# A change to a kernel

A Trainium2 kernel in raw Bass. Each change is traced through the code before it is run; then its result is given, and at the end why.

## The inputs

From the reference program:

~~~python
kernel_name = 'mk_macaron_d2_jaxref_r8_3252b5'
~~~

The reference program's inputs, by name, type and shape:

~~~text
L0_attn_x: float32 [16, 256, 128]
L0_attn_w_qkv: float32 [384, 128]
L0_attn_w_gated: float32 [128, 128]
L0_attn_w_proj: float32 [128, 128]
L0_attn_gn_weight: float32 [128]
L0_attn_gn_bias: float32 [128]
L0_ffn_rW1: float32 [128, 512]
L0_ffn_rb1: float32 [512]
L0_ffn_rW2: float32 [512, 512]
L0_ffn_rb2: float32 [512]
L0_ffn_rW3: float32 [512, 8]
L0_ffn_rb3: float32 [8]
L0_ffn_eW1: float32 [8, 128, 512]
L0_ffn_eb1: float32 [8, 512]
L0_ffn_eW2: float32 [8, 512, 128]
L0_ffn_eb2: float32 [8, 128]
L1_attn_w_qkv: float32 [384, 128]
L1_attn_w_proj: float32 [128, 128]
L1_attn_b_proj: float32 [128]
L1_ffn_wq: float32 [128, 128]
L1_ffn_wk: float32 [128, 128]
L1_ffn_wv: float32 [128, 128]
L1_ffn_wp: float32 [128, 128]
L1_ffn_wo: float32 [128, 128]
L1_ffn_ln1_g: float32 [128]
L1_ffn_ln1_b: float32 [128]
L1_ffn_ln2_g: float32 [128]
L1_ffn_ln2_b: float32 [128]
L1_ffn_sel_w: float32 [128, 32]
L1_ffn_keys: float32 [32, 128, 128]
L1_ffn_values: float32 [32, 128, 128]
~~~

## The kernel

This version passes the check below. Parts that the changes do not touch are left out, as marked.

~~~python
from contextlib import ExitStack
import numpy as np
import concourse.bass as bass
from concourse import mybir
F32 = mybir.dt.float32
F32R = mybir.dt.float32r
BF16 = mybir.dt.bfloat16
U32 = mybir.dt.uint32
ALU = mybir.AluOpType
ACT = mybir.ActivationFunctionType
AX = mybir.AxisListType
P = 128
B, T, C = 16, 256, 128
TT = T // P
# ... lines 15 to 17 left out
KH = HID // P
# ... lines 19 to 31 left out
    def bank(self, item, k):
        return self.psum[:, (item[1] * self.per + k) % self.banks, :]
    def done(self, item, k):
        return self.nth(item, k) + self.banks
class Pool_:
# ... lines 37 to 47 left out
    def sem(self, name):
        self.sems.append(self.nc.alloc_semaphore(f"{self.tag}_{name}"))
        return self.sems[-1]
def is_first(s, at=0):
    return isinstance(s, int) and s == at
def within(s, first, last):
    return not isinstance(s, int) or first <= s <= last
def before(item, n=1):
    return (item[0] - n, (item[1] + n) % 2)
def after(item):
    return (item[0] + 1, (item[1] + 1) % 2)
def routed_ffn(nc, tag, x_sb, k, w):
    G, GT, NB = B // 2, 4, 4
    S = E0 * CAP
    CHUNKS = [(first, min(P, S - first)) for first in range(0, S, P)]
    NW, WHOLE, LEFT = len(CHUNKS), S // P, S % P
    XW = NB * CAP
    W = GT * P
    HR, KR = 4, 3
    x_g = x_sb[:, :, :].rearrange("p (g t) c -> p g t c", t=GT)
    with ExitStack() as ctx:
        a = Pool_(nc, ctx, tag)
        xn = a.sb("xn", [P, 2, GT, C])
        stats, mv = a.sb("stats", [P, GT, 6]), a.sb("mv", [P, GT, 2])
        veps, rstd = a.sb("veps", [P, GT]), a.sb("rstd", [P, GT])
        xt = a.sb("xt", [P, W])
        xt_hi, xt_lo = a.sb("xt_hi", [P, W], F32R), a.sb("xt_lo", [P, W], F32R)
        h1 = a.sb("h1", [P, KH, W])
        h1_hi, h1_lo = a.sb("h1_hi", [P, KH, W], F32R), a.sb("h1_lo", [P, KH, W], F32R)
        h2 = a.sb("h2", [P, KH, W])
        lp = a.sb("lp", [P, W])
        lg, ex, sc = [a.sb(n, [P, GT, E0]) for n in ("lg", "ex", "sc")]
        top, den = a.sb("top", [P, GT]), a.sb("den", [P, GT])
        best, left = a.sb("best", [P, GT, 8]), a.sb("left", [P, GT, E0])
        mask = a.sb("mask", [P, GT, E0], BF16)
        off, pos = a.sb("off", [P, GT, E0]), a.sb("pos", [P, GT, E0])
        d = a.sb("d", [P, GT * E0, CAP])
        xd = a.sb("xd", [P, E0, NB, CAP])
        hh = w.shared[:, 0:HR * KH * XW].rearrange("p (e j s) -> p e j s", e=HR, j=KH)
        eot = a.sb("eot", [P, NB, E0, CAP])
        eos, own = a.sb("eos", [P, NB, NW, C]), a.sb("gts", [P, GT, NW, P])
        stack = [k.qs[:, n, :, :].rearrange("p h t -> p (h t)").bitcast(F32) for n in range(2)]
        turned = [half[:, 0:GT * NW * P].rearrange("p (t v c) -> p t v c", t=GT, v=NW) for half in stack]
        gts = [turned[0], own, turned[1]]
        orders = {"ra": [], "rv": [], "ea": [], "ev": []}
        for s in range(G + 3):
            group, q, e = s - 1, (s - 2) // 2, 4 * (s % 2)
            route, given, expert, closed = s < G, 0 <= group < G, 2 <= s < G + 2, s >= 4 and s % 2 == 0
            if s == 0:
                orders["ra"] += [("x", 0), ("h1", (0, 0)), ("h1", (0, 2))]
                orders["rv"] += [("h1", (0, 1)), ("h1", (0, 3))]
            if given:
                orders["rv"].append(("count", group))
            if route:
                orders["ra"] += [("h2", (s, 0)), ("h2", (s, 2))]
                orders["rv"] += [("h2", (s, 1)), ("h2", (s, 3))]
            if s < G - 1:
                orders["ra"].append(("x", s + 1))
            if route:
                orders["ra"].append(("partial", s))
            if s < G - 1:
                orders["ra"] += [("h1", (s + 1, 0)), ("h1", (s + 1, 2))]
                orders["rv"] += [("h1", (s + 1, 1)), ("h1", (s + 1, 3))]
            if route:
                orders["rv"].append(("logits", s))
            for ring, half in (("ea", 0), ("ev", 1)):
                into = orders[ring]
                if closed:
                    into += [("eos", (q - 1, half)), ("eos", (q - 1, 2 + half))]
                if closed and half:
                    into += [("back", (q - 1, 0)), ("back", (q - 1, 1))]
                if given and group % 2:
                    into.append(("slots", (group, half)))
                if expert:
                    into += [("hidden", (q, e + n)) for n in range(4)]
                if given and group % 2 == 0:
                    into.append(("slots", (group, half)))
                if expert:
                    into.append(("out", (q, e // 2 + half)))
                if given:
                    into += [("weights", (group, half)), ("weights", (group, 2 + half))]
        def ring(name):
            taken = a.sem(f"{name}_taken")
            names = {item for item, _ in orders[name]}
            return Bench(a.ps(name, [P, 2, 512]), a.sem(f"{name}_filled"), {item: taken for item in names}, orders[name])
# ... lines 133 to 141 stand in the diff
        @block.sync
        def _(sp):
            if w.load is not None:
                w.load_router(sp)
                w.load_rest(sp)
                w.load(sp)
                w.load_positions(sp)
        @block.tensor
        def _(pe):
            def turn_x(g):
                ra.free(pe, "x", g)
                pe.wait_ge(xn_ready, (g + 1) * GT)
                for t in range(GT):
                    mm = nc.tensor.transpose(ra.bank("x", g)[:, t * P:(t + 1) * P], xn[:, g % 2, t, :], k.ident)
                mm.then_inc(ra.filled, 1)
            def split_product(out, pairs):
                for j, ((w_hi, w_lo), (v_hi, v_lo)) in enumerate(pairs):
                    nc.tensor.matmul(out, w_hi, v_hi, start=(j == 0), stop=False)
                    nc.tensor.matmul(out, w_hi, v_lo, start=False, stop=False)
                    mm = nc.tensor.matmul(out, w_lo, v_hi, start=False, stop=(j == len(pairs) - 1))
                return mm
            def first_layer1(m):
                pair = (m, m + 1)
                if m == 0:
                    ra.done(pe, "x", 0)
                    pe.wait_ge(w.router_lo_ready, 1)
                for n in pair:
                    ROUTE[n].free(pe, "h1", (0, n))
                    chunk = slice(n * P, (n + 1) * P)
                    nc.tensor.matmul(ROUTE[n].bank("h1", (0, n)), w.rw1_hi[:, chunk], xt_hi[:, :], start=True, stop=False)
                    nc.tensor.matmul(ROUTE[n].bank("h1", (0, n)), w.rw1_lo[:, chunk], xt_hi[:, :], start=False, stop=False)
                if m == 0:
                    pe.wait_ge(xt_ready, 1)
                for n in pair:
                    chunk = slice(n * P, (n + 1) * P)
                    nc.tensor.matmul(ROUTE[n].bank("h1", (0, n)), w.rw1_hi[:, chunk], xt_lo[:, :], start=False, stop=True)\
                        .then_inc(ROUTE[n].filled, 1)
            def layer1(g, m):
                if m == 0:
                    pe.wait_ge(xt_ready, g + 1)
                ROUTE[m].free(pe, "h1", (g, m))
                chunk = slice(m * P, (m + 1) * P)
                split_product(ROUTE[m].bank("h1", (g, m)), [((w.rw1_hi[:, chunk], w.rw1_lo[:, chunk]),
                                                             (xt_hi[:, :], xt_lo[:, :]))]).then_inc(ROUTE[m].filled, 1)
            def layer2(g, m):
                ROUTE[m].free(pe, "h2", (g, m))
                chunk = slice(m * P, (m + 1) * P)
                if m == 0:
                    out = ROUTE[0].bank("h2", (g, 0))
                    if g == 0:
                        pe.wait_ge(w.router_lo_ready, 2)
                    for j in range(KH):
                        ROUTE[j].done(pe, "h1", (g, j))
                        nc.tensor.matmul(out, w.rw2_hi[:, j, chunk], h1_hi[:, j, :], start=(j == 0), stop=False)
                        nc.tensor.matmul(out, w.rw2_lo[:, j, chunk], h1_hi[:, j, :], start=False, stop=False)
                    for j in range(KH):
                        pe.wait_ge(h1_ready, g * KH + j + 1)
                        mm = nc.tensor.matmul(out, w.rw2_hi[:, j, chunk], h1_lo[:, j, :], start=False, stop=(j == KH - 1))
                    mm.then_inc(ROUTE[0].filled, 1)
                    return
                split_product(ROUTE[m].bank("h2", (g, m)), [((w.rw2_hi[:, j, chunk], w.rw2_lo[:, j, chunk]),
                                                             (h1_hi[:, j, :], h1_lo[:, j, :])) for j in range(KH)])\
                    .then_inc(ROUTE[m].filled, 1)
            def partial(g):
                ra.free(pe, "partial", g)
                if g == 0:
                    pe.wait_ge(w.rw3_ready, 1)
                for m in range(KH):
                    ROUTE[m].done(pe, "h2", (g, m))
                for j in range(KH):
                    mm = nc.tensor.matmul(ra.bank("partial", g)[j * 32:(j + 1) * 32, :], w.rw3[:, j, :], h2[:, j, :],
                                          start=True, stop=True)
                mm.then_inc(ra.filled, 1)
            def logits(g):
                rv.free(pe, "logits", g)
                ra.done(pe, "partial", g)
                for t in range(GT):
                    mm = nc.tensor.matmul(rv.bank("logits", g)[:, t * E0:(t + 1) * E0], lp[:, t * P:(t + 1) * P], k.gather,
                                          start=True, stop=True)
                mm.then_inc(rv.filled, 1)
            def count(g):
                rv.free(pe, "count", g)
                pe.wait_ge(mask_step, g + 1)
                for t in range(GT):
                    out = rv.bank("count", g)[:, t * E0:(t + 1) * E0]
                    if t % TT:
                        nc.tensor.matmul(out, k.ones_bf, mask[:, t - 1, :], start=True, stop=False)
                    mm = nc.tensor.matmul(out, k.tri_bf, mask[:, t, :], start=(t % TT == 0), stop=True)
                mm.then_inc(rv.filled, 1)
            def slots(g):
                pe.wait_ge(d_ready, g + 1)
                for b in range(2):
                    EXPERT[b].free(pe, "slots", (g, b))
                    for t in range(TT):
                        u = b * TT + t
                        mm = nc.tensor.matmul(EXPERT[b].bank("slots", (g, b))[:, 0:S], xn[:, g % 2, u, :],
                                              d[:, u * E0:(u + 1) * E0, :], start=(t == 0), stop=(t == TT - 1))
                    mm.then_inc(EXPERT[b].filled, 1)
            def hidden(q, e):
                if e == 0:
                    for b in range(2):
                        EXPERT[b].done(pe, "slots", (2 * q + 1, b))
                for half in range(2):
                    EXPERT[half].free(pe, "hidden", (q, e))
                    for n in range(2):
                        j = 2 * half + n
                        mm = nc.tensor.matmul(EXPERT[half].bank("hidden", (q, e))[:, n * XW:(n + 1) * XW],
                                              w.ew1[:, e, j * P:(j + 1) * P], xd[:, e, :, :], start=True, stop=True)
                    mm.then_inc(EXPERT[half].filled, 1)
            def output(q, e):
                home, pair = EXPERT[e // 2 % 2], (q, e // 2)
                if e % 2 == 0:
                    home.free(pe, "out", pair)
                for half in range(2):
                    EXPERT[half].done(pe, "hidden", (q, e))
                for j in range(KH):
                    mm = nc.tensor.matmul(home.bank("out", pair)[:, e % 2 * XW:(e % 2 + 1) * XW], w.ew2[:, e, j, :],
                                          hh[:, e % HR, j, :], start=(j == 0), stop=(j == KH - 1))
                if e % 2:
                    mm.then_inc(home.filled, 1)
            def turn_weights(g):
                pe.wait_ge(g_ready, g + 1)
                for t in range(GT):
                    EXPERT[t % 2].free(pe, "weights", (g, t))
                    whole = d[:, t * E0:(t + 1) * E0, :].rearrange("p e s -> p (e s)")
                    for v, (first, rows) in enumerate(CHUNKS):
                        mm = nc.tensor.transpose(EXPERT[t % 2].bank("weights", (g, t))[0:rows, v * P:(v + 1) * P],
                                                 whole[:, first:first + rows], k.ident)
                    mm.then_inc(EXPERT[t % 2].filled, 1)
            def turn_slots(q):
                ea.done(pe, "out", (q, 2))
                ev.done(pe, "out", (q, 3))
                for b in range(NB):
                    EXPERT[b % 2].free(pe, "eos", (q, b))
                    whole = eot[:, b, :, :].rearrange("p e s -> p (e s)")
                    for v, (first, rows) in enumerate(CHUNKS):
                        mm = nc.tensor.transpose(EXPERT[b % 2].bank("eos", (q, b))[0:rows, v * P:(v + 1) * P],
                                                 whole[:, first:first + rows], k.ident)
                    mm.then_inc(EXPERT[b % 2].filled, 1)
            def back(q, half):
                g = 2 * q + half
                ev.free(pe, "back", (q, half))
                for b in range(2):
# ... lines 285 to 294 stand in the diff
                group, q, e = s - 1, (s - 2) // 2, 4 * (s % 2)
                route, given, expert, closed = s < G, 0 <= group < G, 2 <= s < G + 2, s >= 4 and s % 2 == 0
                if s == 0:
                    turn_x(0)
                    first_layer1(0)
                    first_layer1(2)
                if s == 2:
                    pe.wait_ge(w.experts_loaded, w.experts_count)
                if s % 2:
                    if expert:
                        hidden(q, e)
                        hidden(q, e + 1)
                    if route:
                        layer2(s, 0)
                    if given:
                        count(group)
                    if expert:
                        hidden(q, e + 2)
                        hidden(q, e + 3)
                    if route:
                        layer2(s, 1)
                    if given:
                        slots(group)
                    if expert:
                        output(q, e)
                        output(q, e + 1)
                    if route:
                        layer2(s, 2)
                    if s < G - 1:
                        turn_x(s + 1)
                    if expert:
                        output(q, e + 2)
                    if route:
                        layer2(s, 3)
                    if expert:
                        output(q, e + 3)
                else:
                    if closed:
                        turn_slots(q - 1)
                    if route:
                        layer2(s, 0)
                    if closed:
                        back(q - 1, 0)
                    if given:
                        count(group)
                    if route:
                        layer2(s, 1)
                    if closed:
                        back(q - 1, 1)
                    if given:
                        slots(group)
                    if expert:
                        hidden(q, e)
                        hidden(q, e + 1)
                    if route:
                        layer2(s, 2)
                    if expert:
                        hidden(q, e + 2)
                        hidden(q, e + 3)
                    if route:
                        layer2(s, 3)
                    if s < G - 1:
                        turn_x(s + 1)
                    if expert:
                        for n in range(4):
                            output(q, e + n)
                if route:
                    partial(s)
                if given:
                    turn_weights(group)
                if s < G - 1:
                    for m in range(KH):
                        layer1(s + 1, m)
                if route:
                    logits(s)
        @block.scalar
        def _(act):
            def route_hidden(g, layer, m):
# ... lines 373 to 393 left out
            def slots(g):
                ea.full(act, "slots", (g, 0))
                if g % 2 == 0 and g:
                    ev.full(act, "hidden", (g // 2 - 1, E0 - 1))
# ... lines 398 to 406 left out
            def output(q, p):
                ea.full(act, "out", (q, p))
                if q and p == 0:
                    ev.full(act, "eos", (q - 1, 3))
# ... lines 411 to 415 left out
            def take_weights(g, t):
                ea.full(act, "weights", (g, t))
                if g >= KR:
                    ev.full(act, "back", ((g - KR) // 2, (g - KR) % 2))
                bank = ea.bank("weights", (g, t))
                nc.scalar.activation(gts[g % KR][:, t, 0:WHOLE, :].rearrange("p v c -> p (v c)"), bank[:, 0:WHOLE * P], ACT.Copy)
                nc.scalar.activation(gts[g % KR][0:LEFT, t, WHOLE, :], bank[0:LEFT, WHOLE * P:NW * P], ACT.Copy).then_inc(ea_taken, 1)
            def take_slots(q, b):
                ea.full(act, "eos", (q, b))
                if q:
                    ev.full(act, "back", (q - 1, 1))
                bank = ea.bank("eos", (q, b))
                nc.scalar.activation(eos[:, b, 0:WHOLE, :].rearrange("p v c -> p (v c)"), bank[:, 0:WHOLE * P], ACT.Copy)
                nc.scalar.activation(eos[0:LEFT, b, WHOLE, :], bank[0:LEFT, WHOLE * P:NW * P], ACT.Copy).then_inc(ea_taken, 1)
# ... lines 430 to 495 left out
        def _(dve):
# ... lines 497 to 537 left out
            def softmax_divide(g):
# ... lines 539 to 542 left out
                if g:
                    dve.wait_ge(g_ready, g)
# ... lines 545 to 560 left out
            def mark(g):
                dve.wait_ge(best_step, g * 3 + 3)
                nc.vector.tensor_scalar(mask[:, :, :], left[:, :, :], 0.0, None, ALU.is_lt).then_inc(mask_step, 1)
                dve.wait_ge(mask_step, g + 1)
                nc.vector.tensor_scalar(off[:, :, :], mask[:, :, :], -1000.0, 1000.0, ALU.mult, ALU.add)\
                    .then_inc(off_ready, 1)
            def place(g):
                dve.wait_ge(off_ready, g + 1)
# ... lines 569 to 574 left out
                nc.vector.tensor_tensor(d[:, :, :], k.iota40.unsqueeze(1).to_broadcast([P, GT * E0, CAP]),
                                        pos[:, :, :].rearrange("p t e -> p (t e)").unsqueeze(2)
                                        .to_broadcast([P, GT * E0, CAP]), ALU.is_equal).then_inc(d_ready, 1)
            def slots(g):
                ev.full(dve, "slots", (g, 1))
                if g % 2 == 0 and g:
                    ev.full(dve, "hidden", (g // 2 - 1, E0 - 1))
                nc.vector.tensor_copy(xd[:, :, 2 * (g % 2) + 1, :],
                                      ev.bank("slots", (g, 1))[:, 0:S].rearrange("p (e s) -> p e s", e=E0)).then_inc(ev_taken, 1)
            def hidden(q, e):
                ev.full(dve, "hidden", (q, e))
                for n in range(2):
                    j = 2 + n
                    last = nc.vector.tensor_scalar(hh[:, e % HR, j, :], ev.bank("hidden", (q, e))[:, n * XW:(n + 1) * XW],
                                                   w.eb1[:, e, j:j + 1], 0.0, ALU.add, ALU.max)
                last.then_inc(ev_taken, 1)
            def output(q, p):
                ev.full(dve, "out", (q, p))
                if q and p == 1:
                    ev.full(dve, "eos", (q - 1, 3))
                for n in range(2):
                    e = 2 * p + n
                    last = nc.vector.tensor_scalar(eot[:, :, e, :], ev.bank("out", (q, p))[:, n * XW:(n + 1) * XW]
                                                   .rearrange("p (b s) -> p b s", b=NB), w.eb2[:, e:e + 1], None, ALU.add)
                last.then_inc(ev_taken, 1)
            def take_weights(g, t):
                ev.full(dve, "weights", (g, t))
                if g >= KR:
                    ev.full(dve, "back", ((g - KR) // 2, (g - KR) % 2))
                bank = ev.bank("weights", (g, t))
                nc.vector.tensor_copy(gts[g % KR][:, t, 0:WHOLE, :].rearrange("p v c -> p (v c)"), bank[:, 0:WHOLE * P])
                nc.vector.tensor_copy(gts[g % KR][0:LEFT, t, WHOLE, :], bank[0:LEFT, WHOLE * P:NW * P]).then_inc(ev_taken, 1)
            def take_slots(q, b):
                ev.full(dve, "eos", (q, b))
                bank = ev.bank("eos", (q, b))
                nc.vector.tensor_copy(eos[:, b, 0:WHOLE, :].rearrange("p v c -> p (v c)"), bank[:, 0:WHOLE * P])
                nc.vector.tensor_copy(eos[0:LEFT, b, WHOLE, :], bank[0:LEFT, WHOLE * P:NW * P]).then_inc(ev_taken, 1)
            def residual(q, half):
                ev.full(dve, "back", (q, half))
                xs = x_g[:, 2 * q + half, :, :].rearrange("p t c -> p (t c)")
                nc.vector.scalar_tensor_tensor(xs, ev.bank("back", (q, half)), 0.5, xs, ALU.mult, ALU.add).then_inc(ev_taken, 1)
# ... lines 616 to 644 left out
                    if expert:
                        hidden(q, e)
                        hidden(q, e + 1)
                    if given:
                        place(group)
                    if s < G - 1:
                        ln_measure(s + 1)
                    if expert:
                        hidden(q, e + 2)
                        hidden(q, e + 3)
                    if route:
                        route_hidden(s, "h2", 1)
                    if given:
                        slots(group)
                    if s < G - 1:
                        ln_apply(s + 1)
                    if route:
                        route_hidden(s, "h2", 3)
                    if expert:
                        output(q, e // 2 + 1)
                else:
                    if closed:
                        residual(q - 1, 0)
                    if s == G + 2:
                        nc.vector.memset(stack[0][32:64, :], 0.0)
                    if given:
                        place(group)
                    if s < G - 1:
                        ln_measure(s + 1)
                    if route:
                        route_hidden(s, "h2", 1)
                    if closed:
                        residual(q - 1, 1)
                    if given:
                        slots(group)
                    if expert:
                        for n in range(4):
                            hidden(q, e + n)
                    if s < G - 1:
                        ln_apply(s + 1)
                    if route:
                        route_hidden(s, "h2", 3)
                    if expert:
                        output(q, e // 2 + 1)
                if given:
                    take_weights(group, 1)
                    take_weights(group, 3)
                if s < G - 1:
                    route_hidden(s + 1, "h1", 1)
                    route_hidden(s + 1, "h1", 3)
                if route:
                    softmax_shift(s)
                if s == 0:
                    dve.wait_ge(w.experts_loaded, w.experts_count)
                    if w.load is not None:
                        w.split_positions(dve)
        @block.gpsimd
        def _(pool):
            def ln_root(g):
                pool.wait_ge(ln_aggr, g + 1)
                nc.gpsimd.tensor_tensor(veps[:, :], mv[:, :, 1], k.eps[:, 0:GT], ALU.add).then_inc(ln_veps, 1)
                pool.wait_ge(ln_veps, g + 1)
                nc.gpsimd.tensor_tensor(rstd[:, :], veps[:, :], k.minus_half[:, 0:GT], ALU.pow).then_inc(ln_rstd, 1)
            def weigh(g):
                EXPERT[1].full(pool, "slots", (g, 1))
                nc.gpsimd.tensor_tensor(d[:, :, :], d[:, :, :], sc[:, :, :].rearrange("p t e -> p (t e)").unsqueeze(2)
                                        .to_broadcast([P, GT * E0, CAP]), ALU.mult).then_inc(g_ready, 1)
            def rest_of_x(g):
                ra.done(pool, "x", g)
                if g:
                    ROUTE[3].full(pool, "h1", (g - 1, 3))
                nc.gpsimd.tensor_tensor(xt_lo[:, :], xt[:, :], xt_hi[:, :], ALU.subtract).then_inc(xt_ready, 1)
            def rest_of_h1(g, m):
                ROUTE[m].done(pool, "h1", (g, m))
                if g:
                    ROUTE[3].full(pool, "h2", (g - 1, 3))
                nc.gpsimd.tensor_tensor(h1_lo[:, m, :], h1[:, m, :], h1_hi[:, m, :], ALU.subtract).then_inc(h1_ready, 1)
            pool.wait_ge(k.loaded, k.loaded_count)
            ln_root(0)
# ... lines 724 to 729 stand in the diff
                if s and s % 2 == 0:
                    weigh(s - 1)
                if s < G - 1:
                    rest_of_x(s + 1)
                if s % 2:
                    weigh(s - 1)
                if s < G - 1:
                    for m in range(KH):
                        rest_of_h1(s + 1, m)
                if s == 1 and w.load is not None:
                    pool.wait_ge(h1_ready, 3 * KH)
                    for n, rows in enumerate((slice(32, 64), slice(64, ROWS))):
                        nc.gpsimd.memset(w.ws[rows, :, :, :].rearrange("p a h t -> p (a h t)"), 0.0).then_inc(w.ws_zeroed, 1)
                        pool.wait_ge(w.ws_zeroed, n + 1)
            pool.wait_ge(g_ready, G)
            if w.load is not None:
                for n, rows in enumerate((slice(32, 64), slice(64, ROWS))):
                    nc.gpsimd.memset(k.ks[rows, :, :, :].rearrange("p a h t -> p (a h t)"), 0.0).then_inc(ks_zeroed, 1)
                    pool.wait_ge(ks_zeroed, n + 1)
            for n, (last, tile, rows) in enumerate((((G // 2 - 2, 1), stack[1], slice(32, 64)), ((G // 2 - 2, 1), stack[1], slice(64, ROWS)),
                                                    ((G // 2 - 1, 0), stack[0], slice(64, ROWS)))):
                EXPERT[1].full(pool, "back", last)
                nc.gpsimd.memset(tile[rows, :], 0.0).then_inc(zeroed, 1)
                pool.wait_ge(zeroed, n + 1)
class Desk:
    def __init__(self, psum, filled, emptied, fills, banks):
        self.psum, self.filled, self.emptied, self.banks = psum, filled, emptied, banks
        self.fills = fills
    def _place(self, it, name):
        s, par = it
        present = [n for n, first in self.fills if within(s, first, first + B - 1)]
        if isinstance(s, int):
            n = sum(1 for u in range(s) for _, first in self.fills if within(u, first, first + B - 1))
            return n + present.index(name), n + present.index(name)
        all_, late = len(self.fills), sum(first for _, first in self.fills)
        at = present.index(name)
        return s * all_ - late + at, (par + 4) * all_ - late + at
    def nth(self, it, name):
        return self._place(it, name)[0] + 1
    def bank(self, it, name):
        return self.psum[:, self._place(it, name)[1] % self.banks, :]
    def done(self, it, name):
        return self.nth(it, name) + self.banks
class Pipeline:
    LAST = B + 2
    @staticmethod
    def start(it):
        return it if within(it[0], 0, B - 1) else None
    @staticmethod
    def prepare(it):
        return before(it) if within(it[0], 1, B) else None
    @staticmethod
    def attend(it):
        return before(it, 2) if within(it[0], 2, B + 1) else None
    @staticmethod
    def finish(it):
        return before(it, 3) if within(it[0], 3, B + 2) else None
    @staticmethod
    def run(eng, step):
        for s in range(Pipeline.LAST + 1):
            step((s, s % 2))
def heads_of(v):
    def at(vm, par, t):
        whole = vm[:, par, t, :, :]
        return bass.AP(whole.tensor, whole.offset, [list(whole.ap[0]), [C + HD, QUAD], [QUAD * HD, H // QUAD], [1, HD]])
    return at(*v)
STACKED = 16 * 2 * len(RUNS)
def slots_of(part, run, each, n):
    return bass.AP(part.tensor, part.offset, [[each, run], [H * n, HD], [1, H * n]])
USED = 6 * HD
BOUNCED, LANDED = 16 * 6, 16 * 2
def write_slots(sp, parts, scratch, bounced):
    slots = scratch.rearrange("u n c t -> u c n t")
    sp.dma_start(slots[0, :, 0:3, :], parts[:, 0, 0, :].unsqueeze(1).to_broadcast([P, 3, T])).then_inc(bounced, 16)
    sp.dma_start(slots[0, :, 3:5, :], parts[:, 1, 0, :].unsqueeze(1).to_broadcast([P, 2, T])).then_inc(bounced, 16)
    sp.dma_start(slots[0, :, 5:6, :], parts[:, 2:3, 0, :]).then_inc(bounced, 16)
    sp.dma_start(slots[1, :, 0:3, :], parts[:, 0:3, 1, :]).then_inc(bounced, 16)
    sp.dma_start(slots[1, :, 3:5, :], parts[:, 0:2, 1, :]).then_inc(bounced, 16)
    sp.dma_start(slots[1, :, 5:6, :], parts[:, 0:1, 1, :]).then_inc(bounced, 16)
class Bench:
    def __init__(self, psum, filled, emptied, order, banks=2):
        self.psum, self.filled, self.emptied, self.order, self.banks = psum, filled, emptied, order, banks
        self.place = {item: n for n, item in enumerate(order)}
        self.turn = {}
        for n, (name, i) in enumerate(order):
            self.turn[name, i] = 1 + sum(1 for other, _ in order[:n] if emptied[other] is emptied[name])
    def bank(self, name, i):
        return self.psum[:, self.place[name, i] % self.banks, :]
# ... lines 818 to 824 left out
def retention(nc, tag, x_sb, k, io):
# ... lines 826 to 828 left out
    with ExitStack() as ctx:
# ... lines 830 to 855 left out
        desk_taken, desk_turned = a.sem("desk_taken"), a.sem("desk_turned")
        emptied = {name: desk_taken for name in ("xt", "o", "gm", "v", "gv", "g")}
        emptied.update(q=desk_turned, k=desk_turned)
        desk = Bench(a.ps("desk", [P, 2, 512]), a.sem("desk_filled"), emptied, order)
        (loaded, vm_zero, ln_stats, ln_aggr, ln_veps, ln_rstd, xn_ready, q_ready, k_ready, part0, rest0,
         part1, parts_ready, bounced, stacked, sd_filled, so_filled, masked, copied, av_done, y_stats, y_aggr, dm_ready,
         qv_ready, y_veps, y_rstd, ga_ready, nb_ready, yn_ready, gated_ready, x_done, gnw_ready) = [a.sem(n) for n in (
             "loaded vm_zero ln_stats ln_aggr ln_veps ln_rstd xn_ready q_ready k_ready part0 rest0 "
             "part1 parts_ready bounced stacked sd_filled so_filled masked copied av_done y_stats y_aggr dm_ready "
             "qv_ready y_veps y_rstd ga_ready nb_ready yn_ready gated_ready x_done gnw_ready").split()]
# ... lines 866 to 872 left out
        def _(sp):
# ... lines 874 to 877 left out
            for i in range(B):
# ... lines 879 to 886 left out
                for u, dst in enumerate((qs, ks)):
# ... lines 888 to 1226 left out
def positions_weights(nc, a, io, w):
    w.selw, w.ln = a.sb("selw", [P, E1]), a.sb("ln", [P, 4])
    w.ws = a.sb("ws", [ROWS, 2, H, C], BF16)
    w.small_loaded, w.small_count = a.sem("small_loaded"), 32
    w.wp_loaded, w.wp_split, w.wp_bounced, w.ws_stacked, w.ws_zeroed = [a.sem(n) for n in (
        "wp_loaded", "wp_split", "wp_bounced", "ws_stacked", "ws_zeroed")]
    scratch = nc.dram_tensor("wp_scratch", (6, P, C), BF16, kind="Internal").ap()
    def load(sp):
# ... lines 1235 to 1242 left out
        for first, run in RUNS:
            for u in range(2):
                sp.dma_start(w.ws[first * HD:(first + run) * HD, u, :, :].rearrange("s h f -> s (h f)"),
# ... lines 1246 to 1248 left out
    def split(dve):
        dve.wait_ge(w.wp_loaded, 16)
        nc.vector.tensor_copy(w.wp_parts[:, 0, :, :], w.wp[:, :, :]).then_inc(w.wp_split, 1)
        dve.wait_ge(w.wp_split, 1)
        nc.vector.tensor_tensor(w.wp_rest[:, :, :], w.wp[:, :, :], w.wp_parts[:, 0, :, :], ALU.subtract)\
            .then_inc(w.wp_split, 1)
        dve.wait_ge(w.wp_split, 2)
        nc.vector.tensor_copy(w.wp_parts[:, 1, :, :], w.wp_rest[:, :, :]).then_inc(w.wp_split, 1)
        dve.wait_ge(w.wp_split, 3)
        nc.vector.tensor_tensor(w.wp_parts[:, 2, :, :], w.wp_rest[:, :, :], w.wp_parts[:, 1, :, :], ALU.subtract)\
            .then_inc(w.wp_split, 1)
    w.load_positions, w.split_positions = load, split
# ... lines 1261 to 1274 left out
class Forerun:
    COUNT = 2
    QK, REST = (14, 27), (17, 29)
    def __init__(self, nc, a, tag, x_sb, k, io, room):
# ... lines 1279 to 1294 left out
        (self.loaded, self.wq_scaled, self.ln_stats, self.ln_aggr, self.ln_veps, self.ln_rstd, self.xn_ready, self.filled, self.taken,
         self.rest0, self.part1, self.parts_ready, self.bounced, self.stacked) = [a.sem(n) for n in (
             "loaded wq_scaled ln_stats ln_aggr ln_veps ln_rstd xn_ready filled taken rest0 part1 parts_ready bounced "
             "stacked").split()]
# ... lines 1299 to 1309 left out
    def read(self, sp, i):
        sp.wait_ge(self.bounced, (i + 1) * BOUNCED)
        for u, dst in enumerate((self.k.qs, self.k.ks)):
# ... lines 1313 to 1402 left out
def plain_attention(nc, tag, x_sb, k, io, begun, lead, room):
    x_b = x_sb[:, :, :].rearrange("p (b t) c -> p b t c", t=TT)
    NS, NB, VB, SB, PB = 16, 3, 4, 2, 3
    SCORES, TURNED = 2 * NS, 3 * NS + 2
    HALF = H // 2
# ... lines 1408 to 1410 left out
    with ExitStack() as ctx:
# ... lines 1412 to 1436 left out
        desk_taken, yn_ready = a.sem("desk_taken"), a.sem("yn_ready")
        emptied = {name: desk_taken for name in ("m0", "m1", "xt", "v", "qk", "yb", "o", "lxt", "lqk", "lv")}
        emptied["yt"] = yn_ready
        desk = Bench(a.ps("desk", [P, 2, 512]), a.sem("desk_filled"), emptied, order)
# ... lines 1441 to 1443 left out
        (loaded, picked, vm_zero, vm_ready, ones_set, ones_copied, third_clear, sr_filled, nm_ready, split, mf_clear, st_filled, pr_ready, av_done, y_copied,
         rz_ready, bias_added, x_done) = [a.sem(n) for n in (
             "loaded picked vm_zero vm_ready ones_set ones_copied third_clear sr_filled nm_ready split mf_clear st_filled pr_ready av_done y_copied "
             "rz_ready bias_added x_done").split()]
        moved = [a.sem(f"moved{n}") for n in range(2)]
# ... lines 1449 to 1456 left out
        def at(s, n, slot, first=0):
            i = batch(s, slot // NS) if n == slot % NS else None
            return i if i is not None and i >= first else None
# ... lines 1460 to 1463 left out
        def _(sp):
# ... lines 1465 to 1480 left out
            for s in range(MADE, B + 3):
# ... lines 1482 to 1485 left out
                if MADE <= s < B:
# ... lines 1487 to 1493 left out
                    for u, dst in enumerate((queries(s), keys(s))):
# ... lines 1495 to 1508 left out
        def _(pe):
# ... lines 1510 to 1555 left out
            def project(s, n):
                for half in range(2):
                    i = at(s, n, SCORES + 11 + half * 8)
                    if i is not None:
                        name = f"m{half}"
                        pe.wait_ge(split, (2 * i + half) * 6 + 6)
# ... lines 1562 to 1756 left out
        def _(dve):
# ... lines 1758 to 1767 left out
            def maxima(i, n):
# ... lines 1769 to 1771 left out
                if n % (NS // 2) == 0 and q >= 2:
                    dve.wait_ge(split, (q - 2) * 6 + 3)
# ... lines 1774 to 1822 left out
        def _(pool):
# ... lines 1824 to 1834 left out
            def split_maxima(i, half):
# ... lines 1836 to 1840 left out
                first, second, third = (mf[:, half, :, n * HALF:(n + 1) * HALF] for n in range(3))
                nc.gpsimd.tensor_copy(b1[:, :, :], whole).then_inc(split, 1)
                pool.wait_ge(split, q * 6 + 1)
                nc.gpsimd.tensor_tensor(r1[:, :, :], whole, b1[:, :, :], ALU.subtract).then_inc(split, 1)
                pool.wait_ge(split, q * 6 + 2)
                nc.gpsimd.tensor_tensor(first, whole, r1[:, :, :], ALU.subtract).then_inc(split, 1)
                nc.gpsimd.tensor_copy(b2[:, :, :], r1[:, :, :]).then_inc(split, 1)
                pool.wait_ge(split, q * 6 + 4)
                nc.gpsimd.tensor_tensor(third, r1[:, :, :], b2[:, :, :], ALU.subtract).then_inc(split, 1)
                pool.wait_ge(split, q * 6 + 5)
                nc.gpsimd.tensor_tensor(second, r1[:, :, :], third, ALU.subtract).then_inc(split, 1)
# ... lines 1852 to 1891 left out
            def clear_values():
# ... lines 1893 to 1895 left out
                for first in (16, 2 * C):
                    nc.gpsimd.memset(bass.AP(whole.tensor, whole.offset + first, [list(whole.ap[0]), [QUAD * C, VB * TT], [C + 1, 2],
# ... lines 1898 to 1903 left out
class Lead:
    def __init__(self, nc, a, tag, x_sb, k, w, io):
# ... lines 1906 to 1918 left out
        (self.loaded, self.wq_scaled, self.vm_zero, self.pe_split, self.ln_stats, self.ln_aggr, self.ln_veps, self.ln_rstd,
         self.ln_minus, self.ln_shift, self.src_ready, self.xn_ready, self.rest1, self.part2, self.parts_ready, self.bounced, self.stacked, self.passed) = [
             a.sem(n) for n in (
                 "loaded wq_scaled vm_zero pe_split ln_stats ln_aggr ln_veps ln_rstd ln_minus ln_shift src_ready xn_ready "
                 "rest1 part2 parts_ready bounced stacked passed").split()]
# ... lines 1924 to 1938 left out
    def read(self, sp, i):
        sp.wait_ge(self.bounced, (i + 1) * BOUNCED)
        for u, dst in enumerate((self.k.qs, self.k.ks)):
# ... lines 1942 to 2035 left out
class Opening:
    CHUNK, GT = 8, 4
    def __init__(self, nc, a, tag, k, w, io, x2t, gates):
# ... lines 2039 to 2051 left out
        (self.weights_hi, self.weights_lo, self.x_hi_ready, self.x_lo_ready, self.gturn_done, self.gt_ready, self.gt_stored,
         self.s1_stats, self.s1_aggr, self.s1_veps, self.s1_rstd, self.s1_minus, self.s1_shift, self.x2_ready, self.gate_step,
         self.gates_ready) = [a.sem(n) for n in (
             "weights_hi weights_lo x_hi_ready x_lo_ready gturn_done gt_ready gt_stored s1_stats s1_aggr s1_veps s1_rstd "
             "s1_minus s1_shift x2_ready gate_step gates_ready").split()]
        self.fetched = [a.sem(f"fetched{n}") for n in range(2)]
    def fetch(self, sp):
        for n, name in enumerate(("keys", "values")):
# ... lines 2060 to 2071 left out
    def high_parts(self, pool):
# ... lines 2073 to 2076 left out
        first = self.tiles[:, 0:self.GT // TT, :]
        nc.gpsimd.tensor_copy(self.x_hi[:, :].rearrange("p (b c) -> p b c", c=T), first).then_inc(self.x_hi_ready, 1)
        pool.wait_ge(self.x_hi_ready, 1)
        nc.gpsimd.tensor_tensor(self.x_lo[:, :].rearrange("p (b c) -> p b c", c=T), first,
# ... lines 2081 to 2142 left out
def relative_attention(nc, tag, x_sb, k, io, w, opening, lead=None):
# ... lines 2144 to 2147 left out
    with ExitStack() as ctx:
# ... lines 2149 to 2163 left out
        sr = Ring(a.ps("sr", [P, SB, 512]), a.sem("sr_filled"), a.sem("sr_emptied"), NR, SB)
        tr = [Ring(a.ps(f"tr{e}", [P, 1, 512]), a.sem(f"tr{e}_filled"), a.sem(f"tr{e}_emptied"), NR // 2, 1)
              for e in range(2)]
        y_ps = a.ps("y", [P, 512])
        desk = Desk(a.ps("desk", [P, 1, 512]), a.sem("desk_filled"), a.sem("desk_emptied"),
                    [("rz", 3), ("v", 1), ("o", 3), ("xt", 0), ("qk", 0), ("x2t", 3), ("sel", 3)], 1)
        AT = {"xt": 8, "qk": 10, "x2t": 12, "sel": 14, "src": 11, "ln": 2}
        ur = Ring(a.ps("ur", [P, 2, 512]), a.sem("ur_filled"), a.sem("ur_emptied"), H, 2)
        nm_ready, av_done, rz_ready, rz8_ready, yn_ready, rr_ready, rr_hi_ready, rr_lo_ready = [a.sem(n) for n in (
            "nm_ready av_done rz_ready rz8_ready yn_ready rr_ready rr_hi_ready rr_lo_ready").split()]
# ... lines 2174 to 2182 left out
        def relating(it, n, ahead=AHEAD):
# ... lines 2184 to 2188 left out
        def later_than(b, first):
            return not isinstance(b[0], int) or b[0] >= first
# ... lines 2191 to 2518 left out
def mixture(nc, tag, x_sb, k, io, x2t, gates, opening, then=None, out=None):
    G, GT, HB, RB, GB, SB = 8, 4, 4, 3, 2, 4
    LAG, W = 3, GT * P
    CHUNK, LOADED = 8, 4
    N = G * E1
    with ExitStack() as ctx:
# ... lines 2525 to 2527 left out
        halves = {name: (a.sb(f"{name}_hi", [P, E1 - first, P], F32R), a.sb(f"{name}_lo", [P, E1 - first, P], F32R))
                  for name, first in (("keys", CHUNK), ("values", 0))}
# ... lines 2530 to 2541 left out
        (hr_filled, ht_ready, hi_ready, lo_ready, out_done, yt_ready, turn_done, x_done, late_filled, late_taken) = [a.sem(n) for n in (
            "hr_filled ht_ready hi_ready lo_ready out_done yt_ready turn_done x_done late_filled late_taken").split()]
        stored = a.sem("stored")
        fetched = opening.fetched + [a.sem(f"fetched{n}") for n in range(2, SB)]
        gate_in = [a.sem(f"gate_in{n}") for n in range(GB)]
# ... lines 2547 to 2551 left out
        CHUNKS = [(name, c) for c in range(0, E1, CHUNK) for name in ("keys", "values")]
        ORDER = {item: n for n, item in enumerate(CHUNKS)}
# ... lines 2554 to 2560 left out
        def chunk_of(name, part, c):
            first = c - (CHUNK if name == "keys" else 0)
            return halves[name][part][:, first:first + CHUNK, :]
# ... lines 2564 to 2568 left out
        def _(sp):
            def fetch(n):
                name, c = CHUNKS[n]
# ... lines 2572 to 2592 left out
            for q in range(N // LOADED):
# ... lines 2594 to 2597 left out
                if q < len(CHUNKS) - SB:
# ... lines 2599 to 2605 left out
            for s in range(SB):
                sp.wait_ge(fetched[s], 16 * (len(CHUNKS) // SB))
# ... lines 2608 to 2675 left out
        def _(act):
            def split_weights(n):
                name, c = CHUNKS[n]
# ... lines 2679 to 2698 left out
            for n in range(N):
# ... lines 2700 to 2710 left out
                if n % 3 == 0 and n // 3 + 2 < len(CHUNKS):
# ... lines 2712 to 2724 left out
        def _(dve):
            def rest_of_weights(n):
                name, c = CHUNKS[n]
# ... lines 2728 to 2735 left out
            for n in range(N):
# ... lines 2737 to 2745 left out
                if n % 3 == 0 and n // 3 + 2 < len(CHUNKS):
# ... lines 2747 to 2781 left out
def constants(nc, a, cst):
# ... lines 2783 to 2785 left out
    half = a.sb("half", [P, 24])
# ... lines 2787 to 2794 left out
    k.table, k.bf, k.half, k.source = table, bf, half, cst
    k.loaded, k.loaded_count = a.sem("loaded"), 6
    k.x_first, k.x_rest = a.sem("x_first"), a.sem("x_rest")
    k.qs, k.ks = a.sb("qs", [P, 2, H, T], BF16), a.sb("ks", [KROWS, 2, H, T], BF16)
    return k
def load_x(nc, k, x, x_sb, w):
    with ExitStack() as ctx:
        a = Pool_(nc, ctx, "load")
        table_in = a.sem("table_in")
        x_t, first = x.rearrange("b (t p) c -> p (b t) c", p=P), 4
        def load_rest(sp):
            sp.dma_start(x_sb[:, first:, :], x_t[:, first:, :]).then_inc(k.x_rest, 16)
# ... lines 2807 to 2809 left out
        def _(sp):
            sp.dma_start(k.table[:, :], k.source).then_inc(table_in, 16)
            sp.dma_start(x_sb[:, 0:first, :], x_t[:, 0:first, :]).then_inc(k.x_first, 16)
# ... lines 2813 to 2822 left out
def layer0_weights(nc, a, io, w):
    w.shared = a.sb("shared", [P, max(HID + KH * HID, 4 * KH * 4 * CAP)])
    w.rw1 = w.shared[:, 0:HID]
    w.rw2 = w.shared[:, HID:HID + KH * HID].rearrange("p (j h) -> p j h", j=KH)
    w.rw3_in, w.rw3, w.rw3_ready = a.sb("rw3_in", [P, KH, E0]), a.sb("rw3", [P, KH, 32]), a.sem("rw3_ready")
    w.rb1, w.rb2, w.rb3 = a.sb("rb1", [P, KH]), a.sb("rb2", [P, KH]), a.sb("rb3", [P, E0])
    w.ew1, w.ew2 = a.sb("ew1", [P, E0, HID]), a.sb("ew2", [P, E0, KH, C])
    w.eb1, w.eb2 = a.sb("eb1", [P, E0, KH]), a.sb("eb2", [P, E0])
    w.rw1_hi, w.rw1_lo = a.sb("rw1_hi", [P, HID], F32R), a.sb("rw1_lo", [P, HID], F32R)
    w.rw2_hi, w.rw2_lo = a.sb("rw2_hi", [P, KH, HID], F32R), a.sb("rw2_lo", [P, KH, HID], F32R)
    w.wp, w.wp_rest = a.sb("wp", [P, 2, C]), a.sb("wp_rest", [P, 2, C])
    w.wp_parts = a.sb("wp_parts", [P, 3, 2, C], BF16)
    w.router_hi_ready, w.router_lo_ready = a.sem("router_hi_ready"), a.sem("router_lo_ready")
    w.layer1_loaded, w.layer1_count = a.sem("layer1_loaded"), 16 * 2
    w.router_loaded, w.router_count = a.sem("router_loaded"), 16 * 4
    w.experts_loaded, w.experts_count = a.sem("experts_loaded"), 16 * 4
# ... lines 2839 to 2883 left out
    half = np.arange(0, HD, 2)
# ... lines 2885 to 2901 left out
def layouts(v):
# ... lines 2903 to 2909 left out
    out = {
        "x": v["L0_attn_x"],
        "rW1": v["L0_ffn_rW1"], "rb1": col(v["L0_ffn_rb1"]),
        "rW2": v["L0_ffn_rW2"].reshape(KH, P, HID).transpose(1, 0, 2), "rb2": col(v["L0_ffn_rb2"]),
        "rW3": v["L0_ffn_rW3"].reshape(KH, P, E0).transpose(1, 0, 2), "rb3": v["L0_ffn_rb3"],
        "eW1": v["L0_ffn_eW1"].transpose(1, 0, 2),
        "eb1": v["L0_ffn_eb1"].reshape(E0, KH, P).transpose(2, 0, 1),
        "eW2": v["L0_ffn_eW2"].reshape(E0, KH, P, C).transpose(2, 0, 1, 3), "eb2": v["L0_ffn_eb2"].T,
# ... lines 2918 to 2940 left out
~~~

## The check

Each version is built for the chip and then run in the instruction-level simulator with its race detector on. The run must end, and the outputs must be finite and agree with the reference within bounds. A version can fail by a data race, a semaphore race, a deadlock, NaN or inf, wrong values, a read of memory that it has not written, or a refusal by the build. The simulator fills memory that was never written with NaN and refuses most reads of bytes that still belong to an earlier tile.

## Change 1, to the kernel above

~~~diff
--- before.py
+++ after.py
@@ -133,9 +133,9 @@
         ra, rv, ea, ev = ring("ra"), ring("rv"), ring("ea"), ring("ev")
         ra_taken, rv_taken, ea_taken, ev_taken = ra.emptied["x"], rv.emptied["h1"], ea.emptied["slots"], ev.emptied["slots"]
         (ln_stats, ln_aggr, ln_veps, ln_rstd, xn_ready, top_ready, lg_ready, ex_ready, den_step, sc_ready, best_step,
-         mask_step, off_ready, d_ready, g_ready, xt_ready, h1_ready, zeroed, ks_zeroed) = [a.sem(n) for n in (
+         mask_step, off_ready, d_ready, g_ready, padded, xt_ready, h1_ready, zeroed, ks_zeroed) = [a.sem(n) for n in (
              "ln_stats ln_aggr ln_veps ln_rstd xn_ready top_ready lg_ready ex_ready den_step sc_ready best_step "
-             "mask_step off_ready d_ready g_ready xt_ready h1_ready zeroed ks_zeroed").split()]
+             "mask_step off_ready d_ready g_ready padded xt_ready h1_ready zeroed ks_zeroed").split()]
         block = ctx.enter_context(nc.Block())
         ROUTE = (ra, rv, ra, rv)
         EXPERT = (ea, ev)
@@ -285,10 +285,12 @@
                     EXPERT[b].done(pe, "eos", (q, 2 * half + b))
                 ea.done(pe, "weights", (g, 2))
                 ev.done(pe, "weights", (g, 3))
+                if q == 0 and half == 0:
+                    pe.wait_ge(padded, 1 + KR)
                 for t in range(GT):
-                    for v, (first, rows) in enumerate(CHUNKS):
-                        mm = nc.tensor.matmul(ev.bank("back", (q, half))[:, t * P:(t + 1) * P], gts[g % KR][0:rows, t, v, :],
-                                              eos[0:rows, 2 * half + t // TT, v, :], start=(v == 0), stop=(v == NW - 1))
+                    for v in range(NW):
+                        mm = nc.tensor.matmul(ev.bank("back", (q, half))[:, t * P:(t + 1) * P], gts[g % KR][:, t, v, :],
+                                              eos[:, 2 * half + t // TT, v, :], start=(v == 0), stop=(v == NW - 1))
                 mm.then_inc(ev.filled, 1)
             pe.wait_ge(k.loaded, k.loaded_count)
             for s in range(G + 3):
@@ -724,6 +726,10 @@
             rest_of_x(0)
             for m in range(KH):
                 rest_of_h1(0, m)
+            pool.wait_ge(h1_ready, KH)
+            for n, tile in enumerate([eos] + gts):
+                nc.gpsimd.memset(tile[LEFT:P, :, WHOLE, :], 0.0).then_inc(padded, 1)
+                pool.wait_ge(padded, n + 1)
             for s in range(G + 1):
                 if s < G - 1:
                     ln_root(s + 1)
~~~

### Trace

1. The diff, hunk by hunk.
 - Hunk 1: adds a semaphore `padded` to the unpacked tuple and to the name string.
 - Hunk 2: in PE `back`, adds `pe.wait_ge(padded, 1 + KR)` at `q == 0 and half == 0`. Both operands of the loop over `v` now take all 128 partitions of `gts[g % KR][:, t, v, :]` and `eos[:, 2 * half + t // TT, v, :]`, where they took `0:rows`.
 - Hunk 3: on gpsimd, after `rest_of_h1(0, m)`, adds `pool.wait_ge(h1_ready, KH)` and four memsets of `tile[LEFT:P, :, WHOLE, :]` over `[eos] + gts`. Each increments `padded` and is waited for.

2. Names. The tuple reads `... d_ready, g_ready, padded, xt_ready, h1_ready, zeroed, ks_zeroed` and the string reads `d_ready g_ready padded xt_ready h1_ready zeroed ks_zeroed`. The new name holds the same position in both, and both have 20 entries. No existing semaphore shifts. One more semaphore is taken through `a.sem`. The Trainium skill, in its architecture overview, gives 256 per core. The total in use across the whole kernel cannot be formed from the printed lines, but this function takes about 28.

3. Shapes. The experts run `e = 4 * (s % 2)` plus 0..3, so E0 = 8. `k.iota40` is broadcast against CAP, so CAP = 40 and S = 320. CHUNKS = (0,128), (128,128), (256,64), which gives NW = 3, WHOLE = 2, LEFT = 64. The memset covers partitions 64..127, 4 middle entries, chunk 2 and 128 columns. `eos` is [P, NB=4, 3, 128] and each `gts` is [P, 4, 3, 128], so index 2 is in bounds for all four tiles. The start partition is 64, with 64 partitions. All four tiles are SBUF; GpSimd's lack of PSUM access does not matter.

4. Are all bytes read by the widened matmul written first? For v = 0 and 1, `take_weights` writes `gts[g % KR][:, t, 0:WHOLE, :]` on all 128 partitions, and `take_slots` does the same for `eos`. The old code already read those rows in full, because rows = 128 there. For v = 2, partitions 0..63 come from `[0:LEFT, t, WHOLE, :]` and `eos[0:LEFT, b, WHOLE, :]`. Partitions 64..127 come only from the new memsets. The four tiles are eos, gts[0], gts[1] and gts[2], so KR = 3 buffers plus eos are all covered. No NaN fill is left under the read.

5. Could the padding be overwritten later in the function? The printed writers of `eos` and `gts` are the two `take_*` functions on ACT and DVE, and they never touch partitions 64..127 of chunk 2. gts[0] and gts[2] are views of `k.qs` through `stack`. The other printed writers of `stack` are the closing memsets. DVE writes `stack[0][32:64, :]` at s = G + 2 = 10. The pool writes `stack[1]` after back (2,1), and `stack[0][64:ROWS]` after back (3,0). They write 0.0 in any case.

6. Do those closing memsets race with the wider reads? The last g using gts[2] is 5 = back (2,1). The pool waits `EXPERT[1].full(pool, "back", (2, 1))` before zeroing stack[1]. gts[0] is last used by g = 6 = back (3,0); g = 7 uses gts[1], which is `own` and not part of stack. The pool waits for (3,0) before `stack[0][64:ROWS]`. DVE's memset of `stack[0][32:64]` follows `residual(3, 0)`, whose first line is `ev.full(dve, "back", (3, 0))`. The increment sits on the last matmul of the group, and matmuls complete in program order per the TensorE page of the Trainium skill. Rows 64..127 are therefore no longer being read when they are zeroed.

7. Is the first read ordered after the padding? `back` is first called at s = 4: q = 1, so `back(q - 1, 0)` = back(0, 0). There `pe.wait_ge(padded, 1 + KR)` waits for 4. `padded` goes 1, 2, 3, 4, each increment on a memset, and each is followed by `pool.wait_ge(padded, n + 1)`. The value 4 is reached only when all four are complete. Later calls are behind this wait on the same queue. The guard needs no repetition because the padding is never rewritten before its last read.

8. Do the memsets collide with ACT or DVE writing the tiles? `take_weights(0, t)` runs around s = 1 with no wait of its own on `padded`. It writes partitions 0..127 of chunks 0,1 and partitions 0..63 of chunk 2. The memset writes partitions 64..127 of chunk 2. No byte is shared. On partitions 64..127 the two patterns interleave in the free dimension, chunks 0,1 against chunk 2. The passing kernel already has such interleaving without an order: DVE writes `xd[:, :, 2 * (g % 2) + 1, :]` while ACT's `slots` takes the other half's bank. Its writing line is left out, but PE reads all of `xd[:, e, :, :]`, so that slot has its own writer. The exact byte sets are disjoint here.

9. Does an earlier owner of `k.qs` still use it when the pool memset runs? The memset comes after `pool.wait_ge(h1_ready, KH)`, so after PE, ACT and DVE have all worked in this block on group 0. The block was opened by `ctx.enter_context(nc.Block())`. The sync engine of this block loads only weights and the rest of `x`, through `w.load_router`, `w.load_rest`, `w.load` and `w.load_positions`; the last fills `w.ws`, not `k.qs`. If the function is called again, attention's leftovers in `k.qs` are padded over again by the same loop. The calling lines are left out.

10. Can the new pool waits hang? `h1_ready` is incremented by the four `rest_of_h1(0, m)` just issued, so it reaches 4 = KH with no outside help. The following `ln_root(1)` only runs later. ln_root(1) needs `ln_aggr` ≥ 2 from DVE, and nothing needed by the memsets depends on back(0,0). PE reaches its `padded` wait at s = 4, long after the pool passed that point, and the pool's progress up to the memsets depends only on group 0 routing. No cycle forms.

11. Neighbours on GpSimd. Consecutive Pool instructions are not a barrier between Q7 cores, as the GPSIMD page states. Each memset is waited for, and `ln_root(1)` writes `veps` and `rstd`, which are other buffers. The added `h1_ready` wait drains the preceding subtracts.

12. Matmul legality and value. K = 128 for both operands, fp32 as before, both starting at partition 0, with output [128, 128] inside a 512-column bank. The stationary operand is `[128, 128]`. start at v = 0 and stop at v = 2 match the old flags. The extra 64 products per output are 0.0 × 0.0, so the sum is unchanged.

13. Weighing. No fault was found. The riskiest new access is PE's read of `gts[g % KR][64:128, t, 2, :]` inside `k.qs`; it is closed by the four-tile memset loop together with `pe.wait_ge(padded, 1 + KR)` before back(0, 0). What remains is the left-out text around `k.qs` and the number of semaphores. The version is expected to pass.

Verdict before the run: it passes the check (chance of passing: 93 in 100).

### Result

The version passed the check. It also gave the right result on a Trainium2 chip.

## Why change 1 passed

A near version failed with a data race:

~~~text
RaceCondition: Serialization hazard (Pool instruction with Q7 core 4 writing SBUF partitions 64-79 then Pool instruction with Q7 core 0 writing SBUF partitions 64-79): the earlier instruction is Pool instruction #12 and engine Pool is only synchronized with Pool instructions through #8 when the current instruction issues; two Q7 cores both reading, or both writing, the same 16 SBUF partitions at the same time can corrupt data and hang the Pool engine (seen on trn2 hardware). Make the Pool engine wait for the earlier instruction's completion before it issues the current one.
Earlier instruction:
[cut]
~~~

From that version to this one:

~~~diff
--- before.py
+++ after.py
@@ -727,6 +727,8 @@
             for m in range(KH):
                 rest_of_h1(0, m)
-            for tile in [eos] + gts:
+            pool.wait_ge(h1_ready, KH)
+            for n, tile in enumerate([eos] + gts):
                 nc.gpsimd.memset(tile[LEFT:P, :, WHOLE, :], 0.0).then_inc(padded, 1)
+                pool.wait_ge(padded, n + 1)
             for s in range(G + 1):
                 if s < G - 1:
~~~

The place most likely to break is the Pool queue around the new memsets. `rest_of_h1(0, m)` works on operands that start at partition 0, so Q7 core 4 serves partitions 64-79. The memset of `tile[LEFT:P, :, WHOLE, :]` starts at 64, so core 0 serves those same partitions. The GPSIMD page of the Trainium skill says consecutive Pool instructions are no barrier between cores. The message adds that two cores both reading, or both writing, the same 16 partitions at the same time can corrupt data and hang the engine; it names partitions, not tiles.

The near version issued the memsets with no wait. Its message names core 4, then core 0, on partitions 64-79, with Pool synchronized only through #8 against instruction #12. The pair is likely an `h1_lo` subtract and the first memset. `pool.wait_ge(h1_ready, KH)` closes that entry edge. `pool.wait_ge(padded, n + 1)` after the last memset closes the exit edge, where `ln_root(1)` returns to start 0. Dropping only that exit wait was not run.

The data side also holds. Four memsets cover `eos` and three `gts` tiles, the zeroed bytes (partitions 64-127 of chunk 2) are disjoint from the bytes that `take_weights` and `take_slots` write, and PE waits for `padded` to reach 1 + 3 = 4 before `back(0, 0)`.

The trace in hindsight. The forecast was right. Steps 4 and 7 settle the data: every row newly read is zeroed, and the read waits for 4. Step 11 names the deciding Pool waits, but argues from "other buffers" and never sees that start partition 64 moves partitions 64-79 from core 4 to core 0. The hazard does not depend on shared bytes.

Step 8 leaned on ACT's left-out write of `xd`, and step 9 on left-out calling lines. The pass settles the open doubts about the semaphore total and the use of `k.qs` for this build.

To carry over. When a Pool instruction on operands starting at a nonzero partition is added among Pool instructions starting at 0, recount which Q7 core serves each 16 partitions and check for a completion wait both before and after it, even where the tiles differ.
